# Edge matmul operands padded to the full 128 partitions: first-layer weights, second-layer weights with bias row, relation matrices, and the hidden, feature and one-hot tiles

A Trainium2 kernel in raw Bass, reviewed for correctness before it was run.

## The reference

~~~python
import numpy as np
import jax
import jax.numpy as jnp
def _softmax(x, axis=-1):
    return jax.nn.softmax(x, axis=axis)
def _gelu(x):
    return jax.nn.gelu(x, approximate=True)
def _silu(x):
    return jax.nn.silu(x)
def _sigmoid(x):
    return jax.nn.sigmoid(x)
def _layernorm(x, axis=-1, eps=1e-05):
    m = jnp.mean(x, axis=axis, keepdims=True)
    v = jnp.var(x, axis=axis, keepdims=True)
    return (x - m) / jnp.sqrt(v + eps)
def _scatter_add(tgt, idx, src, axis=0):
    return tgt.at[idx].add(src)
def _segment_sum(src, seg, n):
    return jax.ops.segment_sum(src, seg, n)
kernel_name = 'mk_gnn_resnorm_d2_gnn_r8_b03b77'
def setup_inputs(seed: int=0):
    np.random.seed(seed)
    _w = jnp.asarray
    def _rec_inputs():
        import jax
        import jax.numpy as jnp
        _gk = jax.random.key(seed)
        x = 8.953e-05 + 1 * jax.random.normal(jax.random.fold_in(_gk, 1), (12500, 16), jnp.float32)
        src = jax.random.randint(jax.random.fold_in(_gk, 2), (400000,), 0, 12500, jnp.int32)
        dst = jnp.minimum((12500 * jax.random.uniform(jax.random.fold_in(_gk, 3), (400000,)) ** 2.0).astype(jnp.int32), 99999)
        _o = jnp.argsort(dst, stable=True)
        src = src[_o]
        dst = dst[_o]
        edge_attr_16 = -0.00010739 + 0.99994 * jax.random.normal(jax.random.fold_in(_gk, 12), (400000, 16), jnp.float32)
        edge_attr_3 = -1.09012e-05 + 0.99985 * jax.random.normal(jax.random.fold_in(_gk, 13), (400000, 3), jnp.float32)
        edge_attr_48 = -3.69585e-06 + 0.999911 * jax.random.normal(jax.random.fold_in(_gk, 14), (400000, 48), jnp.float32)
        edge_type_90 = jax.random.randint(jax.random.fold_in(_gk, 16), (400000,), 0, 90, jnp.int32)
        return (x, src, dst, edge_attr_16, edge_attr_3, edge_attr_48, edge_type_90)
    x, src, dst, edge_attr_16, edge_attr_3, edge_attr_48, edge_type_90 = _rec_inputs()
    def _L0_gnn_setup():
        import jax, jax.numpy as jnp
        import numpy as np
        NS, NV = (16, 4)
        EPS = 1e-05
        N_NODES, N_EDGES = (5000, 50000)
        def _bn_scalar(x, g, b):
            m = x.mean(0)
            v = ((x - m) ** 2).mean(0)
            return (x - m) / jnp.sqrt(v + EPS) * g + b
        def _seg_mean(x, idx, n):
            s = jax.ops.segment_sum(x, idx, num_segments=n)
            c = jax.ops.segment_sum(jnp.ones((idx.shape[0],), x.dtype), idx, num_segments=n)
            return s / jnp.maximum(c, 1.0)[:, None]
        def _edge_weights(edge_attr, w1, b1, w2, b2):
            h = jax.nn.relu(edge_attr @ w1 + b1)
            return h @ w2 + b2
        def _forward(node_attr, edge_attr, edge_vec, fc0_w1, fc0_b1, fc0_w2, fc0_b2, fc1_w1, fc1_b1, fc1_w2, fc1_b2, bn0_gs, bn0_bs, bn0_gv, bn1_gs, bn1_bs, edge_index):
            N = node_attr.shape[0]
            E = edge_attr.shape[0]
            src, dst = (edge_index[0], edge_index[1])
            rhat = edge_vec / (jnp.linalg.norm(edge_vec, axis=-1, keepdims=True) + 1e-12)
            sh1 = rhat * float(np.sqrt(3.0))
            w = _edge_weights(edge_attr, fc0_w1, fc0_b1, fc0_w2, fc0_b2)
            wa = w[:, :NS * NS].reshape(E, NS, NS)
            wb = w[:, NS * NS:].reshape(E, NS, NV)
            x = node_attr[dst]
            inv = float(1.0 / np.sqrt(NS))
            msg_s = jnp.einsum('ei,eij->ej', x, wa) * inv
            msg_v = jnp.einsum('ei,eij,ec->ejc', x, wb, sh1) * inv
            msg = jnp.concatenate([msg_s, msg_v.reshape(E, NV * 3)], axis=-1)
            out = _seg_mean(msg, src, N)
            s0 = _bn_scalar(out[:, :NS], bn0_gs, bn0_bs)
            v0 = out[:, NS:].reshape(N, NV, 3)
            vn = jnp.sqrt((v0 ** 2).mean(axis=(0, 2)) + EPS)
            v0 = v0 / vn[None, :, None] * bn0_gv[None, :, None]
            w = _edge_weights(edge_attr, fc1_w1, fc1_b1, fc1_w2, fc1_b2)
            wa = w[:, :NS * NS].reshape(E, NS, NS)
            wb = w[:, NS * NS:].reshape(E, NV, NS)
            s = s0[dst]
            v = v0[dst]
            path_a = jnp.einsum('ei,eij->ej', s, wa)
            path_b = jnp.einsum('eic,ec,eij->ej', v, sh1, wb) * float(1.0 / np.sqrt(3.0))
            msg = (path_a + path_b) * float(1.0 / np.sqrt(NS + NV))
            node1 = _seg_mean(msg, src, N)
            return _bn_scalar(node1, bn1_gs, bn1_bs)
        key = jax.random.key(seed)
        ks = jax.random.split(key, 8)
        d = 3 * NS
        wn = NS * NS + NS * NV
        g = lambda k, shape, sc: jax.random.normal(k, shape, jnp.float32) * sc
        return {'node_attr': g(ks[0], (N_NODES, NS), 1.0), 'edge_attr': g(ks[1], (N_EDGES, d), 1.0), 'edge_vec': g(ks[2], (N_EDGES, 3), 1.0), 'fc0_w1': g(ks[3], (d, d), d ** (-0.5)), 'fc0_b1': jnp.zeros((d,), jnp.float32), 'fc0_w2': g(ks[4], (d, wn), d ** (-0.5)), 'fc0_b2': jnp.zeros((wn,), jnp.float32), 'fc1_w1': g(ks[5], (d, d), d ** (-0.5)), 'fc1_b1': jnp.zeros((d,), jnp.float32), 'fc1_w2': g(ks[6], (d, wn), d ** (-0.5)), 'fc1_b2': jnp.zeros((wn,), jnp.float32), 'bn0_gs': jnp.ones((NS,), jnp.float32), 'bn0_bs': jnp.zeros((NS,), jnp.float32), 'bn0_gv': jnp.ones((NV,), jnp.float32), 'bn1_gs': jnp.ones((NS,), jnp.float32), 'bn1_bs': jnp.zeros((NS,), jnp.float32), 'edge_index': jax.random.randint(ks[7], (2, N_EDGES), 0, N_NODES)}
    _L0_gnn_all = _L0_gnn_setup()
    _L0_gnn_in = {k: v for k, v in _L0_gnn_all.items() if k in ('fc0_w1', 'fc0_b1', 'fc0_w2', 'fc0_b2', 'fc1_w1', 'fc1_b1', 'fc1_w2', 'fc1_b2', 'bn0_gs', 'bn0_bs', 'bn0_gv', 'bn1_gs', 'bn1_bs')}
    del _L0_gnn_all
    def _L1_gnn_setup():
        import jax, jax.numpy as jnp
        import numpy as np
        N, E, IN, OUT, R, B = (6250, 100000, 16, 16, 90, 30)
        key = jax.random.key(seed)
        ks = jax.random.split(key, 9)
        h = jax.random.normal(ks[0], (N, IN), dtype=jnp.float32)
        he = jax.random.normal(ks[1], (E, IN), dtype=jnp.float32)
        Ws = jax.random.normal(ks[2], (OUT, IN), dtype=jnp.float32) * 0.1
        Wa = jax.random.normal(ks[3], (1, 3 * OUT), dtype=jnp.float32) * 0.1
        weight = jax.random.normal(ks[4], (B, IN, OUT), dtype=jnp.float32) * 0.1
        w_comp = jax.random.normal(ks[5], (R, B), dtype=jnp.float32) * 0.1
        src = jax.random.randint(ks[6], (E,), 0, N)
        dst = jax.random.randint(ks[7], (E,), 0, N)
        rel_type = jax.random.randint(ks[8], (E,), 0, R)
        return {'h': h, 'he': he, 'Ws': Ws, 'Wa': Wa, 'weight': weight, 'w_comp': w_comp, 'src': src, 'dst': dst, 'rel_type': rel_type}
    _L1_gnn_all = _L1_gnn_setup()
    _L1_gnn_in = {k: v for k, v in _L1_gnn_all.items() if k in ('Ws', 'Wa', 'weight', 'w_comp')}
    del _L1_gnn_all
    return {'x': x, 'src': src, 'dst': dst, 'edge_attr_16': edge_attr_16, 'edge_attr_3': edge_attr_3, 'edge_attr_48': edge_attr_48, 'edge_type_90': edge_type_90, 'L0_gnn_fc0_w1': _L0_gnn_in['fc0_w1'], 'L0_gnn_fc0_b1': _L0_gnn_in['fc0_b1'], 'L0_gnn_fc0_w2': _L0_gnn_in['fc0_w2'], 'L0_gnn_fc0_b2': _L0_gnn_in['fc0_b2'], 'L0_gnn_fc1_w1': _L0_gnn_in['fc1_w1'], 'L0_gnn_fc1_b1': _L0_gnn_in['fc1_b1'], 'L0_gnn_fc1_w2': _L0_gnn_in['fc1_w2'], 'L0_gnn_fc1_b2': _L0_gnn_in['fc1_b2'], 'L0_gnn_bn0_gs': _L0_gnn_in['bn0_gs'], 'L0_gnn_bn0_bs': _L0_gnn_in['bn0_bs'], 'L0_gnn_bn0_gv': _L0_gnn_in['bn0_gv'], 'L0_gnn_bn1_gs': _L0_gnn_in['bn1_gs'], 'L0_gnn_bn1_bs': _L0_gnn_in['bn1_bs'], 'L1_gnn_Ws': _L1_gnn_in['Ws'], 'L1_gnn_Wa': _L1_gnn_in['Wa'], 'L1_gnn_weight': _L1_gnn_in['weight'], 'L1_gnn_w_comp': _L1_gnn_in['w_comp']}
def reference(x, src, dst, edge_attr_16, edge_attr_3, edge_attr_48, edge_type_90, L0_gnn_fc0_w1, L0_gnn_fc0_b1, L0_gnn_fc0_w2, L0_gnn_fc0_b2, L0_gnn_fc1_w1, L0_gnn_fc1_b1, L0_gnn_fc1_w2, L0_gnn_fc1_b2, L0_gnn_bn0_gs, L0_gnn_bn0_bs, L0_gnn_bn0_gv, L0_gnn_bn1_gs, L0_gnn_bn1_bs, L1_gnn_Ws, L1_gnn_Wa, L1_gnn_weight, L1_gnn_w_comp):
    import jax
    import jax.numpy as jnp
    def _L0_gnn_ref(node_attr, edge_attr, edge_vec, fc0_w1, fc0_b1, fc0_w2, fc0_b2, fc1_w1, fc1_b1, fc1_w2, fc1_b2, bn0_gs, bn0_bs, bn0_gv, bn1_gs, bn1_bs, edge_index):
        import jax, jax.numpy as jnp
        import numpy as np
        NS, NV = (16, 4)
        EPS = 1e-05
        N_NODES, N_EDGES = (5000, 50000)
        def _bn_scalar(x, g, b):
            m = x.mean(0)
            v = ((x - m) ** 2).mean(0)
            return (x - m) / jnp.sqrt(v + EPS) * g + b
        def _seg_mean(x, idx, n):
            s = jax.ops.segment_sum(x, idx, num_segments=n)
            c = jax.ops.segment_sum(jnp.ones((idx.shape[0],), x.dtype), idx, num_segments=n)
            return s / jnp.maximum(c, 1.0)[:, None]
        def _edge_weights(edge_attr, w1, b1, w2, b2):
            h = jax.nn.relu(edge_attr @ w1 + b1)
            return h @ w2 + b2
        def _forward(node_attr, edge_attr, edge_vec, fc0_w1, fc0_b1, fc0_w2, fc0_b2, fc1_w1, fc1_b1, fc1_w2, fc1_b2, bn0_gs, bn0_bs, bn0_gv, bn1_gs, bn1_bs, edge_index):
            N = node_attr.shape[0]
            E = edge_attr.shape[0]
            src, dst = (edge_index[0], edge_index[1])
            rhat = edge_vec / (jnp.linalg.norm(edge_vec, axis=-1, keepdims=True) + 1e-12)
            sh1 = rhat * float(np.sqrt(3.0))
            w = _edge_weights(edge_attr, fc0_w1, fc0_b1, fc0_w2, fc0_b2)
            wa = w[:, :NS * NS].reshape(E, NS, NS)
            wb = w[:, NS * NS:].reshape(E, NS, NV)
            x = node_attr[dst]
            inv = float(1.0 / np.sqrt(NS))
            msg_s = jnp.einsum('ei,eij->ej', x, wa) * inv
            msg_v = jnp.einsum('ei,eij,ec->ejc', x, wb, sh1) * inv
            msg = jnp.concatenate([msg_s, msg_v.reshape(E, NV * 3)], axis=-1)
            out = _seg_mean(msg, src, N)
            s0 = _bn_scalar(out[:, :NS], bn0_gs, bn0_bs)
            v0 = out[:, NS:].reshape(N, NV, 3)
            vn = jnp.sqrt((v0 ** 2).mean(axis=(0, 2)) + EPS)
            v0 = v0 / vn[None, :, None] * bn0_gv[None, :, None]
            w = _edge_weights(edge_attr, fc1_w1, fc1_b1, fc1_w2, fc1_b2)
            wa = w[:, :NS * NS].reshape(E, NS, NS)
            wb = w[:, NS * NS:].reshape(E, NV, NS)
            s = s0[dst]
            v = v0[dst]
            path_a = jnp.einsum('ei,eij->ej', s, wa)
            path_b = jnp.einsum('eic,ec,eij->ej', v, sh1, wb) * float(1.0 / np.sqrt(3.0))
            msg = (path_a + path_b) * float(1.0 / np.sqrt(NS + NV))
            node1 = _seg_mean(msg, src, N)
            return _bn_scalar(node1, bn1_gs, bn1_bs)
        return _forward(node_attr, edge_attr, edge_vec, fc0_w1, fc0_b1, fc0_w2, fc0_b2, fc1_w1, fc1_b1, fc1_w2, fc1_b2, bn0_gs, bn0_bs, bn0_gv, bn1_gs, bn1_bs, edge_index)
    def _L1_gnn_ref(h, he, Ws, Wa, weight, w_comp, src, dst, rel_type):
        import jax, jax.numpy as jnp
        import numpy as np
        N, E, IN, OUT, R, B = (6250, 100000, 16, 16, 90, 30)
        n_nodes, in_dim = h.shape
        num_bases, _, out_dim = weight.shape
        num_rels = w_comp.shape[0]
        V = weight.reshape(in_dim, num_bases, out_dim)
        W_rel = jnp.matmul(w_comp, V).reshape(num_rels, in_dim, out_dim)
        h_src = h[src]
        z_src = h_src @ Ws.T
        z_dst = h[dst] @ Ws.T
        z_e = he @ Ws.T
        e = jnp.concatenate([z_src, z_e, z_dst], axis=1) @ Wa.T
        msg = jnp.einsum('ei,eio->eo', h_src, W_rel[rel_type]) * e
        h_out = jax.ops.segment_sum(msg, dst, num_segments=n_nodes)
        return h_out
    edge_index = jnp.stack([src, dst])
    x = _layernorm(x + _L0_gnn_ref(x, edge_attr_48, edge_attr_3, L0_gnn_fc0_w1, L0_gnn_fc0_b1, L0_gnn_fc0_w2, L0_gnn_fc0_b2, L0_gnn_fc1_w1, L0_gnn_fc1_b1, L0_gnn_fc1_w2, L0_gnn_fc1_b2, L0_gnn_bn0_gs, L0_gnn_bn0_bs, L0_gnn_bn0_gv, L0_gnn_bn1_gs, L0_gnn_bn1_bs, edge_index), axis=-1)
    x = _layernorm(x + _L1_gnn_ref(x, edge_attr_16, L1_gnn_Ws, L1_gnn_Wa, L1_gnn_weight, L1_gnn_w_comp, src, dst, edge_type_90), axis=-1)
    return x
_drawn_inputs = setup_inputs
def setup_inputs(seed=0):
    import zlib
    import numpy as np
    out = dict(_drawn_inputs(seed))
    spreads = {'L0_gnn_fc0_b1': (0.0, 0.1),
     'L0_gnn_fc0_b2': (0.0, 0.1),
     'L0_gnn_fc1_b1': (0.0, 0.1),
     'L0_gnn_fc1_b2': (0.0, 0.1),
     'L0_gnn_bn0_gs': (1.0, 0.2),
     'L0_gnn_bn0_bs': (0.0, 0.1),
     'L0_gnn_bn0_gv': (1.0, 0.2),
     'L0_gnn_bn1_gs': (1.0, 0.2),
     'L0_gnn_bn1_bs': (0.0, 0.1)}
    factors = {}
    for name, (base, spread) in spreads.items():
        noise = np.random.default_rng([zlib.crc32(name.encode()), seed]).standard_normal(out[name].shape)
        drawn = base * np.exp(spread * noise) if base else spread * noise
        out[name] = jnp.asarray(drawn.astype(out[name].dtype))
    for name, factor in factors.items():
        out[name] = (out[name] * factor).astype(out[name].dtype)
    return out
~~~

## The kernel before

This version passed the check below.

Parts that the change does not touch are left out, as marked.

~~~python
from contextlib import ExitStack
import concourse.bass as bass
from concourse import mybir
FP32 = mybir.dt.float32
BF16 = mybir.dt.bfloat16
U16 = mybir.dt.uint16
I32 = mybir.dt.int32
ALU = mybir.AluOpType
ACT = mybir.ActivationFunctionType
AX = mybir.AxisListType
P = 128
N = 12500
E = 400000
NT = E // P
G = 5
U = 5
GE = G * P
NG = NT // G
TURNS = NG // U
NS, NV = 16, 4
DE = 3 * NS
DH = 2 * DE
J = NS + NV
W = NS * J
R, NB = 90, 30
BLK = (N + P - 1) // P
NPAD = BLK * P
LAST = N - (BLK - 1) * P
ROWS = NPAD + P
F0, F1 = 32, 16
EPS = 1e-5
BATCHES = [(0, 2), (2, 5)]
BANK = 512
BATCH = 14
ROWS_AT = G * F0
# ... lines 36 to 56 left out
def build(nc, x, eaT, he, ev, indices, dst_cols, dst_first, meta, w1, b1, w2, bn0, bn1, ws, wa, basis, comp, out):
    ctx = ExitStack()
    with ctx:
        def sb(name, shape, dt=FP32, on=ctx):
            return on.enter_context(nc.sbuf_tensor(name, shape, dt))
        def ps(name, shape, on=ctx):
            return on.enter_context(nc.psum_tensor(name, shape, FP32))
        def sem(name, on=ctx):
            return on.enter_context(nc.semaphore(name))
        def dram(name, shape, dt=FP32):
            return nc.dram_tensor(name, shape, dt, kind="Internal").ap()
# ... lines 68 to 73 left out
        sv_parts = dram("sv_parts", [ROWS, 3 * F0], BF16)
        short = dram("short", [3, E], U16)
        hidden1 = dram("hidden1", [DE, E])
        x1_tab = dram("x1_tab", [NPAD, NS])
        rel_flat = dram("rel_flat", [R * NS * NS])
        ones = sb("ones", [P, P])
        upper = sb("upper", [P, P])
        spare = sb("spare", [P, 1])
        spare_i = sb("spare_i", [P, 1], I32)
        lane = sb("lane", [P, 1])
        lane_i = sb("lane_i", [P, 1], I32)
        diff_i = sb("diff_i", [P, P], I32)
        places_i = sb("places_i", [P, P], I32)
        places = sb("places", [P, P])
        eye = sb("eye", [F0, F0])
        mask = sb("mask", [P, BLK])
        node_i = sb("node_i", [P, BLK], I32)
        w1_sb = sb("w1_sb", [DH, DH])
        b1_sb = sb("b1_sb", [DH, 1])
        w2_sb = sb("w2_sb", [DH + 1, 2, W])
        bn0_sb = sb("bn0_sb", [P, 2 * NS + NV])
        bn1_sb = sb("bn1_sb", [P, 2 * NS])
        ws_sb = sb("ws_sb", [NS, NS])
        wa_sb = sb("wa_sb", [NS, 3])
        wa_rep = sb("wa_rep", [NS, 3, P])
        u_all = sb("u_all", [P, 3, NS])
        rel_parts = sb("rel_parts", [R, 3, (NS + 1) * NS], BF16)
        rhat = sb("rhat", [P, NT, 3])
        x_sb = sb("x_sb", [P, BLK, NS])
        x1_sb = sb("x1_sb", [P, BLK, NS])
        inv_count = sb("inv_count", [P, BLK])
        first = sb("first", [P, NG], I32)
        minus_node = sb("minus_node", [P, NG])
        from_first = sb("from_first", [P, NT])
        dest_all = sb("dest_all", [P, NT], I32)
        outside = sb("outside", [P, 1], I32)
        def split_rows(chain, src, parts, rest):
            chain(nc.vector.tensor_copy(parts[:, :, 0, :], src))
            chain(nc.vector.tensor_tensor(rest[0], src, parts[:, :, 0, :], ALU.subtract))
            chain(nc.vector.tensor_copy(parts[:, :, 1, :], rest[0]))
            chain(nc.vector.tensor_tensor(rest[1], rest[0], parts[:, :, 1, :], ALU.subtract))
            chain(nc.vector.tensor_copy(parts[:, :, 2, :], rest[1]))
        with ExitStack() as st:
            zeros = sb("zeros", [P, 2 * ROWS * F0 // P // 2], on=st)
            basis_sb = sb("basis_sb", [NB, NS * NS], on=st)
            comp_sb = sb("comp_sb", [NB, R], on=st)
            rel_p = sb("rel_p", [R, NS * NS], on=st)
            rel_io = sb("rel_io", [R, NS, NS], on=st)
            rel_oi = sb("rel_oi", [R, NS + 1, NS], on=st)
            rest = sb("rest", [R, 2, (NS + 1) * NS], on=st)
            ev_sb = sb("ev_sb", [P, NT, 3], on=st)
            len2 = sb("len2", [P, NT], on=st)
# ... lines 126 to 128 left out
            long_sb = rhat[:].rearrange("p t k -> p (t k)").rearrange("p (k t) -> p k t", k=3).bitcast(I32)
            short_sb = sb("short_sb", [P, 3, NT], U16, on=st)
            x_split = dest_all[:, 0:BLK * 3 * NS // 2].bitcast(BF16).rearrange("p (b k f) -> p b k f", k=3, f=NS)
            x_rest = [x1_sb[:], root[:, 0:BLK * NS].rearrange("p (b f) -> p b f", f=NS)]
# ... lines 133 to 160 left out
            def _(sp):
# ... lines 162 to 166 left out
                sp.dma_start(ev_sb[:], ev).then_inc(ev_in, 16)
                load(w1_sb[:], w1)
                load(b1_sb[:], b1)
                load(w2_sb[:], w2)
                load(bn0_sb[:], bn0.partition_broadcast(P))
                load(bn1_sb[:], bn1.partition_broadcast(P))
                load(ws_sb[:], ws)
                load(wa_sb[:], wa)
# ... lines 175 to 178 left out
                load(x_sb[0:LAST, BLK - 1, :], x[(BLK - 1) * P:N, :])
                load(first[:], dst_first.partition_broadcast(P))
                load(dst_sb, dst_cols)
                sp.wait_ge(shortened, 1)
                for k in range(3):
                    sp.dma_start(short[k:k + 1, :].rearrange("a (p c) -> (a p) c", p=P), short_sb[:, k, :]).then_inc(short_out, 16)
                for a in acc0 + acc1 + acc2:
                    width = ROWS * a.shape[1] // P
                    sp.dma_start(a.rearrange("(p r) f -> p (r f)", p=P), zeros[:, 0:width]).then_inc(cleared, 16)
                sp.wait_ge(rel_copied, 1)
                sp.dma_start(rel_flat.rearrange("(i r o) -> r i o", i=NS, r=R),
# ... lines 190 to 193 left out
                sp.dma_start(x_tab[0:NPAD, :].rearrange("(b p) f -> p b f", p=P), x_sb[:]).then_inc(x_out, 16)
                sp.dma_start(x_tab[NPAD:ROWS, :], zeros[:, 0:NS]).then_inc(x_out, 16)
                sp.dma_start(sv_tab[NPAD:ROWS, :], zeros[:, 0:F0]).then_inc(x_out, 16)
                sp.wait_ge(cleared, 16 * 3 * G)
                sp.wait_ge(split, 1)
                sp.dma_start(x_parts[0:NPAD, :].rearrange("(b p) f -> p b f", p=P),
                             x_split.rearrange("p b k f -> p b (k f)")).then_inc(x_out, 16)
                no_parts = zeros[:, 0:3 * F0 // 2].bitcast(BF16)
                sp.dma_start(x_parts[NPAD:ROWS, :], no_parts[:, 0:3 * NS]).then_inc(x_out, 16)
                sp.dma_start(sv_parts[NPAD:ROWS, :], no_parts).then_inc(x_out, 16)
# ... lines 204 to 207 left out
                nc.gpsimd.iota(diff_i[:], pattern=[[1, P]], base=0, channel_multiplier=-1)
                nc.gpsimd.iota(places_i[:], pattern=[[1, P]], base=0, channel_multiplier=0)
                nc.gpsimd.iota(lane_i[:], pattern=[[0, 1]], base=0, channel_multiplier=1)
                nc.gpsimd.iota(spare_i[:], pattern=[[0, 1]], base=NPAD, channel_multiplier=1)
                nc.gpsimd.iota(node_i[:], pattern=[[P, BLK]], base=0, channel_multiplier=1).then_inc(iotas, 1)
            @block.vector
            def _(dve):
                done = [0]
                def chain(ins):
                    ins.then_inc(step, 1)
                    done[0] += 1
                    dve.wait_ge(step, done[0])
                nc.vector.memset(zeros[:], 0.0).then_inc(zeroed, 1)
                nc.vector.memset(x_sb[:, BLK - 1, :], 0.0).then_inc(zeroed, 1)
                nc.vector.memset(ones[:], 1.0)
                dve.wait_ge(iotas, 1)
                nc.vector.tensor_scalar(upper[:], diff_i[:], 0.0, None, ALU.is_ge)
                nc.vector.tensor_copy(lane[:], lane_i[:])
                nc.vector.tensor_copy(places[:], places_i[:])
                nc.vector.tensor_scalar(eye[:], diff_i[0:F0, 0:F0], 0.0, None, ALU.is_equal)
                dve.wait_ge(long_in, 16 * 3)
                nc.vector.tensor_copy(short_sb[:], long_sb).then_inc(shortened, 1)
                nc.vector.tensor_copy(spare[:], spare_i[:])
                nc.vector.tensor_scalar(mask[:], node_i[:], float(N), None, ALU.is_lt)
                dve.wait_ge(loaded, 16 * n_loads[0])
                nc.vector.tensor_copy(wa_rep[:], wa_sb[:, :].unsqueeze(2).broadcast_to([NS, 3, P])).then_inc(wa_ready, 1)
                split_rows(chain, x_sb[:], x_split, x_rest)
                nc.vector.drain().then_inc(split, 1)
                by_group = lambda a: a.rearrange("p (n g) -> p n g", g=G)
                chain(nc.vector.tensor_tensor(by_group(from_first[:]), by_group(dst_sb),
                                              first[:, :].unsqueeze(2).broadcast_to([P, NG, G]), ALU.subtract))
                nc.vector.tensor_scalar(minus_node[:], first[:], lane[:], -1.0, ALU.add, ALU.mult)
                chain(nc.vector.tensor_scalar(away[:], from_first[:], 0.0, None, ALU.is_lt))
                chain(nc.vector.reduce_sum(n_out[:, 0:1], away[:], AX.X))
                chain(nc.vector.tensor_scalar(away[:], from_first[:], float(P - 1), None, ALU.is_gt))
                chain(nc.vector.reduce_sum(n_out[:, 1:2], away[:], AX.X))
                nc.vector.tensor_tensor(n_out[:, 2:3], n_out[:, 0:1], n_out[:, 1:2], ALU.add).then_inc(counted, 1)
# ... lines 245 to 249 left out
                dve.wait_ge(products, 1)
                nc.vector.tensor_copy(rel_p[:], ps_rel[:]).then_inc(rel_copied, 1)
                chain(nc.vector.tensor_copy(u_all[:], ps_u[:]))
                dve.wait_ge(rooted, 1)
                chain(nc.vector.tensor_scalar(inv, root, 1e-30, None, ALU.add))
                chain(nc.vector.reciprocal(inv, inv))
                chain(nc.vector.tensor_tensor(inv, inv, len2[:], ALU.mult))
                chain(nc.vector.tensor_tensor(root, root, inv, ALU.add))
                chain(nc.vector.tensor_scalar(root, root, 0.5, 1e-12, ALU.mult, ALU.add))
                chain(nc.vector.reciprocal(inv, root))
                nc.vector.tensor_tensor(rhat[:], ev_sb[:], inv.unsqueeze(2).broadcast_to([P, NT, 3]), ALU.mult)
                dve.wait_ge(rel_in, 16)
                nc.vector.tensor_copy(rel_oi[:, 1:, :], rel_io[:].rearrange("r i o -> r o i"))
                chain(nc.vector.tensor_copy(rel_oi[:, 0, :], u_all[0:R, 0, :]))
                flat = rel_oi[:].rearrange("r o i -> r (o i)")
                chain(nc.vector.tensor_copy(rel_parts[:, 0, :], flat))
                chain(nc.vector.tensor_tensor(rest[:, 0, :], flat, rel_parts[:, 0, :], ALU.subtract))
                chain(nc.vector.tensor_copy(rel_parts[:, 1, :], rest[:, 0, :]))
                chain(nc.vector.tensor_tensor(rest[:, 1, :], rest[:, 0, :], rel_parts[:, 1, :], ALU.subtract))
                chain(nc.vector.tensor_copy(rel_parts[:, 2, :], rest[:, 1, :]))
            @block.scalar
            def _(act):
                act.wait_ge(squared, 1)
                nc.scalar.activation(root, len2[:], ACT.Sqrt).then_inc(rooted, 1)
            @block.tensor
            def _(pe):
                pe.wait_ge(wa_ready, 1)
                nc.tensor.matmul(ps_rel[:], comp_sb[:], basis_sb[:], start=True, stop=True)
                for k in range(3):
                    mm = nc.tensor.matmul(ps_u[:, k, :], wa_rep[:, k, :], ws_sb[:], start=True, stop=True)
                mm.then_inc(products, 1)
                pe.wait_ge(counted, 1)
                nc.tensor.matmul(ps_out[:], ones[:], n_out[:, 2:3], start=True, stop=True).then_inc(out_total, 1)
        def pass_semaphores(layer, st):
            named = lambda what, layers=(0, 1, 2): sem(f"{what}_{layer}", st) if layer in layers else None
            in_ready = [named(f"in_ready{u}") for u in range(U)]
            rows_ready = [named(f"rows_ready{u}") for u in range(U)]
            hidden_out = [named(f"hidden_out{u}", (0,)) for u in range(U)]
# ... lines 288 to 312 left out
            table_out = named("table_out", (2,))
            return (in_ready, rows_ready, hidden_out, added, preset, passed, hid_mm, hid_ready, w_done, mult_done,
                    same_ready, msg_ready, summed, sums_taken, dest_ready, last_ready, offset_ready, turned, filled,
                    reduced, att_ready, measured, reads_ready, rows_mm, rows_taken, placed, turned_up, block_taken, table_out)
        def edge_pass(layer, windowed, semaphores):
            (in_ready, rows_ready, hidden_out, added, preset, passed, hid_mm, hid_ready, w_done, mult_done,
             same_ready, msg_ready, summed, sums_taken, dest_ready, last_ready, offset_ready, turned, filled,
             reduced, att_ready, measured, reads_ready, rows_mm, rows_taken, placed, turned_up, block_taken, table_out) = semaphores
# ... lines 321 to 332 left out
            with ExitStack() as st:
# ... lines 334 to 342 left out
                    table_sb = sb(name("table_sb"), [F0, NPAD + P], on=st)
                    table_rows = rhat[:].rearrange("p t k -> p (t k)")[:, 0:BLK * F0].rearrange("p (b f) -> p b f", f=F0)
                else:
                    keys = sb(name("keys"), [P, U, GE], U16, on=st)
                    same = sb(name("same"), [P, U, G, P], on=st)
                    later = sb(name("later"), [P, U, G], on=st)
                    last = sb(name("last"), [P, U, G], on=st)
                    dest = sb(name("dest"), [P, U, G], I32, on=st)
                    sums = sb(name("sums"), [P, U, G, fw], on=st)
                if by_window:
                    targets = sb(name("targets"), [P, U, GE], U16, on=st)
                    distance = sb(name("distance"), [P, GE], on=st)
                    reads = sb(name("reads"), [P, U, GE], BF16, on=st)
                    window = sb(name("window"), [P, U, 3, gw], BF16, on=st)
                if conv:
                    hid = sb(name("hid"), [DH + 1, U, GE], on=st)
                    turn_prod = sb(name("turn_prod"), [P, U, G, 3 * NV], on=st)
                else:
                    types = sb(name("types"), [R, U, GE], U16, on=st)
                    onehot = sb(name("onehot"), [R, U, GE], BF16, on=st)
                    he_sb = sb(name("he_sb"), [P, U, G, NS], on=st)
                    he_prod = sb(name("he_prod"), [P, U, G, NS], on=st)
                    edge = sb(name("edge"), [P, U, G], on=st)
                    att = sb(name("att"), [P, U, G], on=st)
                if layer == 0:
                    feat = sb(name("feat"), [DH, U, GE], on=st)
                    ps_h = ps(name("ps_h"), [DH, 2, BANK], on=st)
                block = st.enter_context(nc.Block())
                dests = 2 if layer == 0 else 1
                loads = 3 + (layer == 2) + 2 * by_window - into_window
                @block.sync
                def _(sp):
                    def load(turn, u):
                        n = turn * U + u
                        if layer == 0:
                            need(sp, hid_mm, n - U + 1)
                        if layer == 1:
                            need(sp, w_done, 2 * (n - U + 1))
                            sp.sem_inc(passed)
                        if not conv:
                            need(sp, hid_ready, n - U + 1)
# ... lines 384 to 387 left out
                            need(sp, offset_ready, n - U + 1)
                        elif not into_window:
                            need(sp, same_ready, n - U + 1)
                        sp.sem_inc(passed)
                        if not by_window:
                            need(sp, mult_done, 2 * (n - U + 1))
                            sp.sem_inc(passed)
                        e0 = n * GE
                        sp.dma_start(idx[:, u], meta[bass.ds(n, 1)].rearrange("a p k g -> (a p) k g")).then_inc(in_ready[u], 16)
                        if layer == 0:
                            sp.dma_start(feat[0:DE, u, :], eaT[:, bass.ds(e0, GE)]).then_inc(in_ready[u], 16)
                        elif layer == 1:
                            sp.dma_start(hid[0:DE, u, :], hidden1[:, bass.ds(e0, GE)]).then_inc(in_ready[u], 16)
                        else:
                            sp.dma_start(he_sb[:, u], he[bass.ds(n, 1)].rearrange("a p g f -> (a p) g f")).then_inc(in_ready[u], 16)
                            sp.dma_start(types[:, u, :], short[2:3, bass.ds(e0, GE)].partition_broadcast(R)).then_inc(in_ready[u], 16)
                        if by_window:
                            sp.dma_start(targets[:, u, :], short[1:2, bass.ds(e0, GE)].partition_broadcast(P)).then_inc(in_ready[u], 16)
                            base = sp.value_load(first[0:1, bass.ds(n, 1)], min_val=0, max_val=N - 1)
                            sp.dma_start(window[:, u].rearrange("p k f -> p (k f)"),
                                         (x_parts, sv_parts)[layer][bass.ds(base, P), :]).then_inc(in_ready[u], 16)
                        if not into_window:
                            sp.dma_start(keys[:, u, :], short[key:key + 1, bass.ds(e0, GE)].partition_broadcast(P)).then_inc(in_ready[u], 16)
                    def store_hidden(turn, u):
                        n = turn * U + u
                        need(sp, hid_ready, n + 1)
                        sp.sem_inc(passed)
                        sp.dma_start(hidden1[:, bass.ds(n * GE, GE)], hid[DE:DH, u, :]).then_inc(hidden_out[u], 16)
                    need(sp, preset, 1)
                    pipelined(sp, [(0, load)] + ([(2, store_hidden)] if layer == 0 else []))
                    if layer == 0:
# ... lines 419 to 425 left out
                def _(pool):
                    def gather(turn, u):
                        n = turn * U + u
                        need(pool, in_ready[u], 16 * loads * (turn + 1))
                        need(pool, mult_done, 2 * (n - U + 1))
                        pool.sem_inc(passed)
                        for g in range(G):
                            nc.gpsimd.indirect_dma_start(
                                out=rows[:, u, g, :], out_offset=None, in_=table,
                                in_offset=bass.IndirectOffsetOnAxis(ap=idx[:, u, frm, g:g + 1], axis=0),
                            ).then_inc(rows_ready[u], 16)
                    def add(turn, u):
# ... lines 438 to 440 left out
                        for g in range(G):
                            need(pool, added[g], 16 * n)
                            pool.sem_inc(passed)
                            nc.gpsimd.indirect_dma_start(
                                out=acc[g], out_offset=bass.IndirectOffsetOnAxis(ap=dest[:, u, g:g + 1], axis=0),
                                in_=sums[:, u, g, :], in_offset=None, compute_op=ALU.add,
                            ).then_inc(added[g], 16)
                    pipelined(pool, ([] if by_window else [(0, gather)]) + ([] if into_window else [(4, add)]))
# ... lines 449 to 452 left out
                def _(pe):
                    def hidden(turn, u):
                        n = turn * U + u
                        need(pe, in_ready[u], 16 * loads * (turn + 1))
                        need(pe, hid_ready, n)
                        pe.sem_inc(passed)
                        for c in range(2):
                            mm = nc.tensor.matmul(ps_h[:, c, 0:GE // 2], w1_sb[:],
                                                  feat[:, u, c * (GE // 2):(c + 1) * (GE // 2)], start=True, stop=True)
                        mm.then_inc(hid_mm, 1)
                    def read_window(turn, u):
# ... lines 464 to 527 left out
                def _(act):
                    def find_reads(turn, u):
                        n = turn * U + u
                        need(act, in_ready[u], 16 * loads * (turn + 1))
                        need(act, reads_ready, n)
                        nc.scalar.activation(distance[:], targets[:, u, :], ACT.Abs,
                                             bias=minus_node[:, bass.ds(n, 1)]).then_inc(measured, 1)
                        need(act, measured, n + 1)
                        need(act, rows_mm, n - U + 1)
                        nc.scalar.activation(reads[:, u, :], distance[:], ACT.Relu, bias=ones[:, 0:1],
                                             scale=-1.0).then_inc(reads_ready, 1)
                    def relu(turn, u):
# ... lines 540 to 542 left out
                        need(act, hidden_out[u], 16 * turn)
                        nc.scalar.activation(hid[0:DH, u, :].rearrange("p (c e) -> p c e", c=2), ps_h[:, :, 0:GE // 2],
                                             ACT.Relu, bias=b1_sb[:]).then_inc(hid_ready, 1)
                    def take_rows(turn, u):
# ... lines 547 to 552 left out
                    def take_sums(turn, u):
# ... lines 554 to 561 left out
                            nc.scalar.activation(dest[:, u, :], later[:, u, :], ACT.Identity, bias=spare[:]).then_inc(dest_ready, 1)
                        if layer == 0:
                            nc.scalar.activation(dest_all[:, bass.ds(n * G, G)], later[:, u, :], ACT.Identity,
                                                 bias=spare[:]).then_inc(dest_ready, 1)
                        if layer == 1:
                            nc.scalar.activation(dest[:, u, :], dest_all[:, bass.ds(n * G, G)], ACT.Copy).then_inc(dest_ready, 1)
                    need(act, preset, 1)
                    steps = ([(0, find_reads)] if by_window else []) + ([(1, relu)] if layer == 0 else [])
                    steps += ([(1, take_rows)] if by_window else []) + ([] if into_window else [(4, take_sums)])
                    if steps:
                        pipelined(act, steps)
                @block.vector
                def _(dve):
                    if conv:
                        nc.vector.memset(hid[0:DH, :, :], 0.0)
                        nc.vector.memset(hid[DH:DH + 1, :, :], 1.0)
                    if layer == 0:
                        nc.vector.memset(feat[0:DH, :, :], 0.0)
                        nc.vector.memset(msg[:, :, :, J + 3 * NV:J + 3 * NV + 1], 1.0)
                        nc.vector.memset(msg[:, :, :, J + 3 * NV + 1:], 0.0)
                    if into_window:
                        nc.vector.memset(table_sb[:], 0.0)
                    nc.vector.drain().then_inc(preset, 1)
                    need(dve, preset, 1)
                    def find_same(turn, u):
                        n = turn * U + u
                        need(dve, in_ready[u], 16 * loads * (turn + 1))
                        need(dve, summed, n - U + 1)
                        if find_dests:
                            need(dve, dest_ready, (n - U + 1) * dests)
                            for g in range(G):
                                ins = nc.vector.scalar_tensor_tensor(
                                    out=same[:, u, g, :], in0=keys[:, u, g * P:(g + 1) * P], scalar=idx[:, u, to, g:g + 1],
# ... lines 595 to 599 left out
                    def find_last(turn, u):
                        n = turn * U + u
                        need(dve, same_ready, n + 1)
                        nc.vector.tensor_scalar(last[:, u, :], later[:, u, :], 1.0, None, ALU.is_equal).then_inc(last_ready, 1)
                    def find_offset(turn, u):
                        n = turn * U + u
                        need(dve, last_ready, n + 1)
                        nc.vector.scalar_tensor_tensor(out=later[:, u, :], in0=idx[:, u, to, :], scalar=spare[:], in1=last[:, u, :],
                                                       op0=ALU.subtract, op1=ALU.mult).then_inc(offset_ready, 1)
                    def find_place(turn, u):
                        n = turn * U + u
                        need(dve, summed, n - U + 1)
                        for g in range(G):
                            ins = nc.vector.tensor_scalar(in_window[:, u, g, :], places[:], from_first[:, bass.ds(n * G + g, 1)],
                                                          None, ALU.is_equal)
                        ins.then_inc(same_ready, 1)
                    def place(turn, u):
                        n = turn * U + u
                        base = dve.value_load(first[0:1, bass.ds(n, 1)], min_val=0, max_val=N - 1)
                        part = table_sb[:, bass.ds(base, P)]
                        need(dve, placed, n)
                        need(dve, summed, n + 1)
                        nc.vector.tensor_tensor(part, ps_sum[0:fw, 0:P], part, ALU.add).then_inc(placed, 1)
                    def find_type(turn, u):
                        n = turn * U + u
                        need(dve, in_ready[u], 16 * loads * (turn + 1))
                        need(dve, w_done, 2 * (n - U + 1))
                        nc.vector.tensor_scalar(onehot[:, u, :], types[:, u, :], lane[0:R, :], None,
                                                ALU.is_equal).then_inc(hid_ready, 1)
                    def edge_products(turn, u):
                        nc.vector.tensor_tensor(he_prod[:, u], he_sb[:, u],
                                                u_all[:, 1:2, :].broadcast_to([P, G, NS]), ALU.mult).then_inc(turned, 1)
                    def edge_sums(turn, u):
                        need(dve, turned, turn * U + u + 1)
                        nc.vector.reduce_sum(edge[:, u, :], he_prod[:, u], AX.X).then_inc(filled, 1)
                    def rows_here(turn, u):
                        n = turn * U + u
                        if by_window:
                            need(dve, rows_taken, n + 1)
                        else:
                            need(dve, rows_ready[u], 16 * G * (turn + 1))
                    def directions(n):
                        return rhat[:, bass.ds(n * G, G), :].unsqueeze(2).broadcast_to([P, G, NV, 3])
                    def along_products(turn, u):
                        n = turn * U + u
# ... lines 645 to 708 left out
        def node_stage(layer):
            fw = (F0, F1, F0)[layer]
            acc = (acc0, acc1, acc2)[layer]
            with ExitStack() as st:
# ... lines 713 to 739 left out
                def _(sp):
                    for g in range(G):
                        sp.dma_start(parts[:, g], acc[g][0:NPAD, :].rearrange("(b p) f -> p b f", p=P)).then_inc(in_ready, 16)
                    sp.wait_ge(finished, 1)
                    if layer == 0:
# ... lines 745 to 767 left out
                def _(dve):
# ... lines 769 to 776 left out
                    def inverse_root(a, root, out_, spare_, k):
# ... lines 778 to 783 left out
                        chain(nc.vector.reciprocal(out_, spare_))
                    def rows_of(a, n=None):
                        return a.unsqueeze(1).broadcast_to([P, BLK, a.shape[-1]])
                    def layernorm(dst, src):
# ... lines 788 to 794 left out
                        chain(nc.vector.tensor_tensor(dst, src, per[:, 3, :].unsqueeze(2).broadcast_to([P, BLK, NS]), ALU.mult))
                    dve.wait_ge(in_ready, 16 * G)
                    chain(nc.vector.tensor_tensor(tot[:], parts[:, 0], parts[:, 1], ALU.add))
                    for g in range(2, G):
                        chain(nc.vector.tensor_tensor(tot[:], tot[:], parts[:, g], ALU.add))
                    if layer < 2:
# ... lines 801 to 810 left out
                        chain(nc.vector.tensor_scalar(row[:, 3, 0:NS], ps_t[:, 0, 0:NS], 1.0 / N, None, ALU.mult))
                        chain(nc.vector.tensor_tensor(y[:, :, 0:NS], y[:, :, 0:NS], rows_of(row[:, 3, 0:NS]), ALU.subtract))
                        chain(nc.vector.tensor_tensor(y[:, :, 0:NS], y[:, :, 0:NS],
                                                      mask[:, :].unsqueeze(2).broadcast_to([P, BLK, NS]), ALU.mult))
                        chain(nc.vector.tensor_tensor(sq[:, :, 0:NS], y[:, :, 0:NS], y[:, :, 0:NS], ALU.mult))
                        chain(nc.vector.reduce_sum(row[:, 0, 0:NS], sq[:, :, 0:NS].rearrange("p b f -> p f b"), AX.X))
                        if layer == 0:
                            chain(nc.vector.tensor_scalar(per[:, 5, :], inv_count[:], 0.25 * 3.0 ** 0.5, None, ALU.mult))
                            chain(nc.vector.tensor_tensor(y[:, :, J:F0], tot[:, :, NS:NS + 3 * NV],
                                                          per[:, 5, :].unsqueeze(2).broadcast_to([P, BLK, 3 * NV]), ALU.mult))
                            chain(nc.vector.tensor_tensor(sq[:, :, J:F0], y[:, :, J:F0], y[:, :, J:F0], ALU.mult))
                            chain(nc.vector.reduce_sum(row[:, 1, 0:3 * NV], sq[:, :, J:F0].rearrange("p b f -> p f b"), AX.X))
                            chain(nc.vector.reduce_sum(row[:, 0, NS:J], row[:, 1, 0:3 * NV].rearrange("p (k c) -> p k c", c=3), AX.X))
                        over_nodes(None, 1)
                        chain(nc.vector.tensor_scalar(row[:, 1, 0:NS], ps_t[:, 1, 0:NS], 1.0 / N, EPS, ALU.mult, ALU.add))
                        if layer == 0:
# ... lines 827 to 856 left out
                    edge_pass(layer, True, semaphores)
                with nc.Else():
                    edge_pass(layer, False, semaphores)
            node_stage(layer)
def kernel(x, src, dst, edge_attr_16, edge_attr_3, edge_attr_48, edge_type_90, L0_gnn_fc0_w1, L0_gnn_fc0_b1, L0_gnn_fc0_w2,
           L0_gnn_fc0_b2, L0_gnn_fc1_w1, L0_gnn_fc1_b1, L0_gnn_fc1_w2, L0_gnn_fc1_b2, L0_gnn_bn0_gs, L0_gnn_bn0_bs,
           L0_gnn_bn0_gv, L0_gnn_bn1_gs, L0_gnn_bn1_bs, L1_gnn_Ws, L1_gnn_Wa, L1_gnn_weight, L1_gnn_w_comp):
    import numpy as np
    import concourse.bacc as bacc
    from concourse.bass_utils import run_bass_kernel_spmd as run
    def tiles(a):
        return a.reshape(NT, P, *a.shape[1:]).swapaxes(0, 1)
    def groups(a):
        return a.reshape(NG, G, P).transpose(0, 2, 1)
    def second(w, b, by_output):
        w = np.concatenate([w, np.zeros((DH - DE, W), np.float32), b[None]], 0)
        wa, wb = w[:, :NS * NS].reshape(-1, NS, NS), w[:, NS * NS:]
        if by_output:
            wb = wb.reshape(-1, NS, NV)
            return np.concatenate([wb, wa], 2).transpose(0, 2, 1).reshape(-1, W)
        wb = wb.reshape(-1, NV, NS)
        return np.concatenate([wa, wb], 1).transpose(0, 2, 1).reshape(-1, W)
    (x, src, dst, edge_attr_16, edge_attr_3, edge_attr_48, edge_type_90) = (
        np.asarray(a) for a in (x, src, dst, edge_attr_16, edge_attr_3, edge_attr_48, edge_type_90))
    f = np.asarray
    ins = {
        "x": x,
        "eaT": edge_attr_48.T,
        "he": edge_attr_16.reshape(NG, G, P, NS).transpose(0, 2, 1, 3),
        "ev": tiles(edge_attr_3),
        "indices": np.stack([src, dst, edge_type_90]),
        "dst_cols": tiles(dst),
        "dst_first": dst[None, ::GE],
        "meta": np.stack([groups(dst), groups(src)], 2),
        "w1": np.concatenate([np.concatenate([f(L0_gnn_fc0_w1), f(L0_gnn_fc1_w1)], 1), np.zeros((DH - DE, DH), np.float32)], 0),
        "b1": np.concatenate([f(L0_gnn_fc0_b1), f(L0_gnn_fc1_b1)])[:, None],
        "w2": np.stack([second(f(L0_gnn_fc0_w2), f(L0_gnn_fc0_b2), True), second(f(L0_gnn_fc1_w2), f(L0_gnn_fc1_b2), False)], 1),
        "bn0": np.concatenate([f(L0_gnn_bn0_gs), f(L0_gnn_bn0_bs), f(L0_gnn_bn0_gv)])[None],
        "bn1": np.concatenate([f(L0_gnn_bn1_gs), f(L0_gnn_bn1_bs)])[None],
        "ws": f(L1_gnn_Ws),
        "wa": f(L1_gnn_Wa).reshape(3, NS).T,
        "basis": f(L1_gnn_weight).reshape(NS, NB, NS).transpose(1, 0, 2).reshape(NB, NS * NS),
        "comp": f(L1_gnn_w_comp).T,
    }
    ins = {k: np.ascontiguousarray(v) for k, v in ins.items()}
    nc = bacc.Bacc("TRN2", target_bir_lowering=False, num_devices=1)
    args = {k: nc.dram_tensor(k, v.shape, mybir.dt.from_np(v.dtype), kind="ExternalInput").ap() for k, v in ins.items()}
    out = nc.dram_tensor("out", (N, NS), FP32, kind="ExternalOutput").ap()
    build(nc, out=out, **args)
    return run(nc, [ins], core_ids=[0]).results[0]["out"]
~~~

## The change

The edge matmuls contracted over 96, 97 or 90 partitions; this version makes every such operand span all 128. The extra rows contribute nothing: `w1` and `w2` get zero rows on the host, `rel_parts` is cleared before its first 90 rows are filled, and the one-hot compares types against all 128 lanes. The spare rows of `hid` hold 1.0 against zero weights, and those of `feat` hold 0.0. Results should be unchanged while the PE always works with a full-height operand.

~~~diff
--- before.py
+++ after.py
@@ -87,18 +87,18 @@
         places = sb("places", [P, P])
         eye = sb("eye", [F0, F0])
         mask = sb("mask", [P, BLK])
         node_i = sb("node_i", [P, BLK], I32)
-        w1_sb = sb("w1_sb", [DH, DH])
+        w1_sb = sb("w1_sb", [P, DH])
         b1_sb = sb("b1_sb", [DH, 1])
-        w2_sb = sb("w2_sb", [DH + 1, 2, W])
+        w2_sb = sb("w2_sb", [P, 2, W])
         bn0_sb = sb("bn0_sb", [P, 2 * NS + NV])
         bn1_sb = sb("bn1_sb", [P, 2 * NS])
         ws_sb = sb("ws_sb", [NS, NS])
         wa_sb = sb("wa_sb", [NS, 3])
         wa_rep = sb("wa_rep", [NS, 3, P])
         u_all = sb("u_all", [P, 3, NS])
-        rel_parts = sb("rel_parts", [R, 3, (NS + 1) * NS], BF16)
+        rel_parts = sb("rel_parts", [P, 3, (NS + 1) * NS], BF16)
         rhat = sb("rhat", [P, NT, 3])
         x_sb = sb("x_sb", [P, BLK, NS])
         x1_sb = sb("x1_sb", [P, BLK, NS])
         inv_count = sb("inv_count", [P, BLK])
@@ -219,8 +219,9 @@
                     dve.wait_ge(step, done[0])
                 nc.vector.memset(zeros[:], 0.0).then_inc(zeroed, 1)
                 nc.vector.memset(x_sb[:, BLK - 1, :], 0.0).then_inc(zeroed, 1)
                 nc.vector.memset(ones[:], 1.0)
+                nc.vector.memset(rel_parts[:], 0.0)
                 dve.wait_ge(iotas, 1)
                 nc.vector.tensor_scalar(upper[:], diff_i[:], 0.0, None, ALU.is_ge)
                 nc.vector.tensor_copy(lane[:], lane_i[:])
                 nc.vector.tensor_copy(places[:], places_i[:])
@@ -261,13 +262,13 @@
                 dve.wait_ge(rel_in, 16)
                 nc.vector.tensor_copy(rel_oi[:, 1:, :], rel_io[:].rearrange("r i o -> r o i"))
                 chain(nc.vector.tensor_copy(rel_oi[:, 0, :], u_all[0:R, 0, :]))
                 flat = rel_oi[:].rearrange("r o i -> r (o i)")
-                chain(nc.vector.tensor_copy(rel_parts[:, 0, :], flat))
-                chain(nc.vector.tensor_tensor(rest[:, 0, :], flat, rel_parts[:, 0, :], ALU.subtract))
-                chain(nc.vector.tensor_copy(rel_parts[:, 1, :], rest[:, 0, :]))
-                chain(nc.vector.tensor_tensor(rest[:, 1, :], rest[:, 0, :], rel_parts[:, 1, :], ALU.subtract))
-                chain(nc.vector.tensor_copy(rel_parts[:, 2, :], rest[:, 1, :]))
+                chain(nc.vector.tensor_copy(rel_parts[0:R, 0, :], flat))
+                chain(nc.vector.tensor_tensor(rest[:, 0, :], flat, rel_parts[0:R, 0, :], ALU.subtract))
+                chain(nc.vector.tensor_copy(rel_parts[0:R, 1, :], rest[:, 0, :]))
+                chain(nc.vector.tensor_tensor(rest[:, 1, :], rest[:, 0, :], rel_parts[0:R, 1, :], ALU.subtract))
+                chain(nc.vector.tensor_copy(rel_parts[0:R, 2, :], rest[:, 1, :]))
             @block.scalar
             def _(act):
                 act.wait_ge(squared, 1)
                 nc.scalar.activation(root, len2[:], ACT.Sqrt).then_inc(rooted, 1)
@@ -354,19 +355,19 @@
                     distance = sb(name("distance"), [P, GE], on=st)
                     reads = sb(name("reads"), [P, U, GE], BF16, on=st)
                     window = sb(name("window"), [P, U, 3, gw], BF16, on=st)
                 if conv:
-                    hid = sb(name("hid"), [DH + 1, U, GE], on=st)
+                    hid = sb(name("hid"), [P, U, GE], on=st)
                     turn_prod = sb(name("turn_prod"), [P, U, G, 3 * NV], on=st)
                 else:
-                    types = sb(name("types"), [R, U, GE], U16, on=st)
-                    onehot = sb(name("onehot"), [R, U, GE], BF16, on=st)
+                    types = sb(name("types"), [P, U, GE], U16, on=st)
+                    onehot = sb(name("onehot"), [P, U, GE], BF16, on=st)
                     he_sb = sb(name("he_sb"), [P, U, G, NS], on=st)
                     he_prod = sb(name("he_prod"), [P, U, G, NS], on=st)
                     edge = sb(name("edge"), [P, U, G], on=st)
                     att = sb(name("att"), [P, U, G], on=st)
                 if layer == 0:
-                    feat = sb(name("feat"), [DH, U, GE], on=st)
+                    feat = sb(name("feat"), [P, U, GE], on=st)
                     ps_h = ps(name("ps_h"), [DH, 2, BANK], on=st)
                 block = st.enter_context(nc.Block())
                 dests = 2 if layer == 0 else 1
                 loads = 3 + (layer == 2) + 2 * by_window - into_window
@@ -399,9 +400,9 @@
                         elif layer == 1:
                             sp.dma_start(hid[0:DE, u, :], hidden1[:, bass.ds(e0, GE)]).then_inc(in_ready[u], 16)
                         else:
                             sp.dma_start(he_sb[:, u], he[bass.ds(n, 1)].rearrange("a p g f -> (a p) g f")).then_inc(in_ready[u], 16)
-                            sp.dma_start(types[:, u, :], short[2:3, bass.ds(e0, GE)].partition_broadcast(R)).then_inc(in_ready[u], 16)
+                            sp.dma_start(types[:, u, :], short[2:3, bass.ds(e0, GE)].partition_broadcast(P)).then_inc(in_ready[u], 16)
                         if by_window:
                             sp.dma_start(targets[:, u, :], short[1:2, bass.ds(e0, GE)].partition_broadcast(P)).then_inc(in_ready[u], 16)
                             base = sp.value_load(first[0:1, bass.ds(n, 1)], min_val=0, max_val=N - 1)
                             sp.dma_start(window[:, u].rearrange("p k f -> p (k f)"),
@@ -573,11 +574,11 @@
                 @block.vector
                 def _(dve):
                     if conv:
                         nc.vector.memset(hid[0:DH, :, :], 0.0)
-                        nc.vector.memset(hid[DH:DH + 1, :, :], 1.0)
+                        nc.vector.memset(hid[DH:P, :, :], 1.0)
                     if layer == 0:
-                        nc.vector.memset(feat[0:DH, :, :], 0.0)
+                        nc.vector.memset(feat[:], 0.0)
                         nc.vector.memset(msg[:, :, :, J + 3 * NV:J + 3 * NV + 1], 1.0)
                         nc.vector.memset(msg[:, :, :, J + 3 * NV + 1:], 0.0)
                     if into_window:
                         nc.vector.memset(table_sb[:], 0.0)
@@ -623,9 +624,9 @@
                     def find_type(turn, u):
                         n = turn * U + u
                         need(dve, in_ready[u], 16 * loads * (turn + 1))
                         need(dve, w_done, 2 * (n - U + 1))
-                        nc.vector.tensor_scalar(onehot[:, u, :], types[:, u, :], lane[0:R, :], None,
+                        nc.vector.tensor_scalar(onehot[:, u, :], types[:, u, :], lane[:], None,
                                                 ALU.is_equal).then_inc(hid_ready, 1)
                     def edge_products(turn, u):
                         nc.vector.tensor_tensor(he_prod[:, u], he_sb[:, u],
                                                 u_all[:, 1:2, :].broadcast_to([P, G, NS]), ALU.mult).then_inc(turned, 1)
@@ -868,9 +869,9 @@
         return a.reshape(NT, P, *a.shape[1:]).swapaxes(0, 1)
     def groups(a):
         return a.reshape(NG, G, P).transpose(0, 2, 1)
     def second(w, b, by_output):
-        w = np.concatenate([w, np.zeros((DH - DE, W), np.float32), b[None]], 0)
+        w = np.concatenate([w, np.zeros((DH - DE, W), np.float32), b[None], np.zeros((P - DH - 1, W), np.float32)], 0)
         wa, wb = w[:, :NS * NS].reshape(-1, NS, NS), w[:, NS * NS:]
         if by_output:
             wb = wb.reshape(-1, NS, NV)
             return np.concatenate([wb, wa], 2).transpose(0, 2, 1).reshape(-1, W)
@@ -887,9 +888,9 @@
         "indices": np.stack([src, dst, edge_type_90]),
         "dst_cols": tiles(dst),
         "dst_first": dst[None, ::GE],
         "meta": np.stack([groups(dst), groups(src)], 2),
-        "w1": np.concatenate([np.concatenate([f(L0_gnn_fc0_w1), f(L0_gnn_fc1_w1)], 1), np.zeros((DH - DE, DH), np.float32)], 0),
+        "w1": np.concatenate([np.concatenate([f(L0_gnn_fc0_w1), f(L0_gnn_fc1_w1)], 1), np.zeros((P - DE, DH), np.float32)], 0),
         "b1": np.concatenate([f(L0_gnn_fc0_b1), f(L0_gnn_fc1_b1)])[:, None],
         "w2": np.stack([second(f(L0_gnn_fc0_w2), f(L0_gnn_fc0_b2), True), second(f(L0_gnn_fc1_w2), f(L0_gnn_fc1_b2), False)], 1),
         "bn0": np.concatenate([f(L0_gnn_bn0_gs), f(L0_gnn_bn0_bs), f(L0_gnn_bn0_gv)])[None],
         "bn1": np.concatenate([f(L0_gnn_bn1_gs), f(L0_gnn_bn1_bs)])[None],
~~~

## The check

The check is the build for the chip, then a run in the instruction-level simulator with its race detector on. The run must end, and the outputs must be finite and agree with the reference within bounds. The ways it can end:

A. it passes
B. a data race: two accesses to the same memory (SBUF, PSUM or DRAM) that nothing orders, a PSUM bank conflict among them
C. a semaphore race: a wait that different increments can meet, or an increment or clear that is not ordered with a wait and can change what the wait sees
D. deadlock or hang: instructions wait on each other for ever, whether the build finds the cycle, the simulator stops, or the run times out
E. NaN or inf turns up in an output or on the way
F. wrong values: finite, but they differ from the reference by more than the check allows
G. a read of memory that was never written or still holds another tile's data, or an access out of bounds
H. the build refuses the kernel: no space, an operand or instruction that the hardware rules do not allow, or a check of the builder such as low-precision accumulation
I. the chip stops the program with an error

## The review, before the run

**Unwritten rows entering a matmul (the main risk).** Each widened operand needs all 128 rows finite.
- `w1_sb` `[P, DH]`: the host gives 48 + (`P - DE` = 80) = 128 rows, so `load(w1_sb[:], w1)` covers the tile.
- `w2_sb` `[P, 2, W]`: `second` stacks 48 + 48 + 1 + (`P - DH - 1` = 31) = 128 rows. The later reshapes use `-1` on the row axis, so the stack is [128, 2, 320].
- `feat`: `memset(feat[:], 0.0)` covers everything and the DMA fills rows 0:48.
- `hid`: rows 0:96 are set to 0.0 and `hid[DH:P]` to 1.0. The second memset starts at partition 96 and spans 32, which stays inside the last quadrant.
- `types`: the DMA now uses `partition_broadcast(P)`, the form `targets` and `keys` already use.
- `onehot`: `tensor_scalar` writes all 128 rows from `lane[:]`, which is a [P, 1] tile holding 0..127.
- `rel_parts`: the full memset comes first, then rows 0:90 of all three parts are written.

**Values.** The bias row stays at index 96, facing `hid` row 96 = 1.0. Rows 97..127 give 1.0 × 0. In the first matmul, rows 48..127 give 0 × 0. Types run 0..89, so one-hot rows 90..127 are 0 and meet zero rows of `rel_parts`. No product can become NaN, and adding zeros leaves the sums as they were.

**Order of the new memset.** `nc.vector.memset(rel_parts[:], 0.0)` carries no increment of its own. The first overwrite, `rel_parts[0:R, 0, :]`, comes much later on the same engine. Many `chain` calls lie between, each waiting on `step`, and so does the `drain()` behind `split`. The unchanged `memset(ones[:], 1.0)` has the same form: PE reads `ones` behind `counted`, a later DVE increment, and that version passed. PE reads `rel_parts` only in a later block.

**Order of the wider pass memsets.** The `hid` and `feat` memsets precede `nc.vector.drain().then_inc(preset, 1)`. SP and ACT wait with `need(..., preset, 1)` before loading or writing these tiles. Relu writes only `hid[0:DH]` and the layer 1 load only `hid[0:DE]`, so the constant rows are never overwritten.

**Reuse over turns.** Slots are still indexed by `u`. `types` is reloaded behind `need(sp, hid_ready, n - U + 1)`, and `onehot` is rewritten behind `need(dve, w_done, 2 * (n - U + 1))`. The extra rows belong to the same instructions, so the same waits cover them.

**Counts.** No DMA or increment was added or removed. `loads`, `n_loads`, `hid_ready` and `preset` keep their numbers: the broadcast to 128 is still one DMA and 16 increments.

**Space.** A tile with fewer partitions already reserved its bytes on all 128, so the free sizes and the footprint do not grow. PSUM shapes are untouched: `ps_h` stays [96, 2, 512], because the output height is the 96 columns of `w1_sb`.

**Shapes at build.** The `hidden` matmul takes `w1_sb[:]` [128, 96] and `feat[:, u, ...]` [128, 320], and these agree. In the relation split, `flat` and `rest` have 90 rows, and all five statements now slice `rel_parts[0:R]`.

**Least trust.** The matmuls that read `hid` with `w2_sb`, and `onehot` with `rel_parts`, are in lines not shown. If one operand were sliced as `0:DH + 1` or `0:R` and the other taken whole, the contraction sizes would differ and the build would stop. The old tiles had exactly the contraction height, so whole-tile `:` slices are the natural reading, as in `feat[:, u, ...]`. Both operands were widened in every pair.

Chances: A 0.94, B 0.01, C 0.005, D 0.005, E 0.005, F 0.01, G 0.005, H 0.015, I 0.005.

Forecast: A

## The result

The version passed the check.

## An earlier try

An earlier version of this change failed with a data race:

~~~text
RaceCondition: Single-core race (core 0)
WRITE(hid_0w) without proper synchronization with prior op WRITE(hid_0w) which is DVE instruction #44, but this WRITE is only synchronized with DVE instructions through #43.
Prior Instruction I-2283 : DVE Memset out=[dt.float32@hid_0w_set:[[3200, 128], [1, 3200]]] mode=Const constant=0 
Current Instruction I-2284 : DVE Memset out=[dt.float32@hid_0w_set+307200:[[3200, 1], [1, 3200]]] mode=Const constant=1065353216 
~~~

From that version to this one:

~~~diff
--- before.py
+++ after.py
@@ -568,20 +568,20 @@
                             nc.scalar.activation(dest[:, u, :], dest_all[:, bass.ds(n * G, G)], ACT.Copy).then_inc(dest_ready, 1)
                     need(act, preset, 1)
                     steps = ([(0, find_reads)] if by_window else []) + ([(1, relu)] if layer == 0 else [])
                     steps += ([(1, take_rows)] if by_window else []) + ([] if into_window else [(4, take_sums)])
                     if steps:
                         pipelined(act, steps)
                 @block.vector
                 def _(dve):
                     if conv:
-                        nc.vector.memset(hid[:], 0.0)
-                        nc.vector.memset(hid[DH:DH + 1, :, :], 1.0)
+                        nc.vector.memset(hid[0:DH, :, :], 0.0)
+                        nc.vector.memset(hid[DH:P, :, :], 1.0)
                     if layer == 0:
                         nc.vector.memset(feat[:], 0.0)
                         nc.vector.memset(msg[:, :, :, J + 3 * NV:J + 3 * NV + 1], 1.0)
                         nc.vector.memset(msg[:, :, :, J + 3 * NV + 1:], 0.0)
                     if into_window:
                         nc.vector.memset(table_sb[:], 0.0)
                     nc.vector.drain().then_inc(preset, 1)
                     need(dve, preset, 1)
                     def find_same(turn, u):
~~~

## Which parts matter

Each of these was run through the same check:

- the change without its part at lines 100 to 223 (from `rel_parts = sb("rel_parts", [R, 3, (NS + 1) * NS], BF16)`) of the kernel before: was refused by the build ("AssertionError: matmul contraction dimension (K) mismatch: lhsT has 128, rhs has 90 /   line 50, in pipelined: turn_of(it) /   line 48, in turn_of: step(turn, slot)")
- the change without its part at lines 368 to 403 (from `feat = sb(name("feat"), [DH, U, GE], on=st)`) of the kernel before: was refused by the build ("AssertionError: matmul contraction dimension (K) mismatch: lhsT has 128, rhs has 96 /   line 516, in _: pipelined(pe, ([(0, hidden)] if layer == 0 else []) + ([(0, read_window)] if by_window else []) /   line 50, in pipelined: turn_of(it)")
- the change without its part at lines 577 to 627 (from `nc.vector.memset(hid[DH:DH + 1, :, :], 1.0)`) of the kernel before: was refused by the build ("AssertionError: tensor_scalar scalar1 partition size mismatch: AP[0] has 90 partitions, AP[1] has 128 partitions /   line 701, in _: pipelined(dve, [(0, find_type), (0, edge_products)] + ([(0, find_place)] if into_window else [(0, find_same)]) /   line 50, in pipelined: turn_of(it)")

## Why

**The two memsets of `hid`.** This is the place the evidence marks as most fragile. `hid[0:DH]` gets 0.0 and `hid[DH:P]` gets 1.0, that is rows 0..95 and 96..127. The two writes share no byte, so nothing needs to order one against the other. Both come before `nc.vector.drain().then_inc(preset, 1)`, and SP, ACT and DVE wait on `preset` before they go on.

The earlier try cleared all of `hid[:]` and then set row 96 to 1.0. The detector refused it: the second write was "only synchronized with DVE instructions through #43", while the first was #44. Its offset, 307200, is 96 × 3200 elements, which is the start of row 96. Both writes sat on one engine in program order, and that did not count as ordering. The only change from that try to this version is this pair of memsets.

**Why 1.0 in 31 spare rows is harmless.** `second` appends `np.zeros((P - DH - 1, W))` after the bias row, and 48 + 48 + 1 + 31 = 128. The bias stays at row 96, facing 1.0, and rows 97..127 add 1.0 × 0. The memset to 1.0 therefore has to cover row `DH`; it starts there, and not lower, so as not to overlap the memset of `hid[0:DH]`, since rows 48..95 face zero weights too. Leaving those rows unwritten would, if the matmul takes the whole tile, make it read memory that was never written or still holds another tile's data, and zero weights do not excuse such a read. No run shows that: the version without this part stopped at the build, on `lane`.

**The memset of `rel_parts`.** This memset is followed by overlapping writes to `rel_parts[0:R, ...]`, the same pattern that failed for `hid`. Here it is ordered. Between the two, DVE goes through several `chain` calls, the five of `split_rows` first, and each ends in `dve.wait_ge(step, done[0])`. A wait on a later DVE increment covers the earlier instruction, which fits the message's "through #43". Putting the memset directly before the first `rel_parts[0:R, 0, :]` copy, with no wait between, would repeat the earlier pattern (not run).

**`feat` and `w1_sb`.** The host pads `w1` to 48 + 80 rows. `memset(feat[:], 0.0)` covers all 128 rows before `preset`, and the DMA then fills rows 0..47. Without the widened `feat` the build stopped with "lhsT has 128, rhs has 96".

**`types`, `onehot`, `rel_parts`.** The broadcast to `P`, the compare with `lane[:]` and the wider `rel_parts` must change together. With `rel_parts` left at 90 rows the build reported "lhsT has 128, rhs has 90". With `lane[0:R, :]` left in, it reported 90 partitions against 128. Types lie in 0..89, so one-hot rows 90..127 are zero, and they meet zero rows of `rel_parts`.

**What stays open.** The matmuls that read `hid` with `w2_sb` are in lines left out above. The pass shows that their heights agree, not whether both tiles are taken whole. The refused builds show which sizes must match, not what any part does at run time. Whether full height is faster was not run.

## On a chip

The pass does not show any gain in speed from the full-height operands. The Trainium skill, in "TensorE: Matmul & The Clock Gate", gives weight-load time by columns and streaming time by output columns, not by contraction rows, so a gain would have to be measured on a chip.

## The review in hindsight

The forecast was right. What decided it was the row-by-row count of each widened operand (48 + 48 + 1 + 31 for `w2`, 48 + 80 for `w1`), together with the argument that the `rel_parts` memset is ordered by the `chain` waits before its first overwrite. The worry over mismatched contraction sizes was aimed at the right check: two of the versions with a part left out were refused by exactly that assertion.

There is one real gap. The review lists that rows 0:96 "are set to 0.0 and `hid[DH:P]` to 1.0" and checks coverage and the quadrant, but not that the two ranges are disjoint. That is what keeps the pair from racing, because no wait stands between them. The paragraph on the order of the pass memsets treats only the other engines behind `preset`, so the low chance for B was not fully earned. Asking of every pair of DVE writes to one tile "do they overlap, and which wait separates them?" would have closed it.

## What to carry to other kernels

When a tile gets different constants in different rows, write disjoint ranges or put a wait that covers the first write's completion between the writes: a whole-tile memset followed at once by a smaller one on the same engine failed as a race here. When an operand is padded, widen both sides of the matmul, since one side left short was refused at the build, and check that some instruction or load writes every added row: here the copies into `rel_parts` and the load of `feat` stayed short, and memsets fill the rest. Give each spare row a written finite value and make its partner zero.
